# A change to a kernel

A Trainium2 kernel in raw Bass. Each change is traced through the code before it is run; then its result is given, and at the end why.

## The inputs

From the reference program:

~~~python
kernel_name = 'mk_perceiver_d2_seqx_r4_082b63'
~~~

The reference program's inputs, by name, type and shape:

~~~text
x: float32 [8, 64, 512]
ctx_2048: float32 [8, 1601, 512]
itok_BxS_0_1023: int32 [8, 64]
L0_xattn_W_kvc: float32 [512, 128]
L0_xattn_W_dq: float32 [512, 192]
L0_xattn_W_uq: float32 [192, 2048]
L0_xattn_W_qr: float32 [192, 1024]
L0_xattn_W_uk: float32 [128, 2048]
L0_xattn_W_kr: float32 [128, 64]
L0_xattn_W_uv: float32 [128, 2048]
L0_xattn_W_o: float32 [2048, 512]
L0_attn_Wq: float32 [512, 2048]
L0_attn_Wk: float32 [512, 2048]
L0_attn_Wv: float32 [512, 2048]
L0_attn_Wo: float32 [2048, 512]
L0_attn_lambda_init: float32 [16]
L0_ffn_w_gate_up: float32 [4096, 512]
L0_ffn_w_proj: float32 [512, 2048]
L1_xattn_decay: float32 []
L1_xattn_W_in: float32 [512, 512]
L1_xattn_b_in: float32 [512]
L1_xattn_W_out: float32 [512, 512]
L1_xattn_b_out: float32 [512]
L1_xattn_gamma: float32 [512]
L1_xattn_beta: float32 [512]
L1_attn_w_q: float32 [512, 512]
L1_attn_w_k: float32 [128, 512]
L1_attn_w_v: float32 [128, 512]
L1_attn_w_o: float32 [512, 512]
L1_attn_q_gain: float32 [16]
L1_ffn_SU_ug: float32 [512]
L1_ffn_SU_dp: float32 [2048]
L1_ffn_Wscale_ug: float32 [4096]
L1_ffn_Wscale_dp: float32 [512]
L1_ffn_W_up: float32 [2048, 512]
L1_ffn_W_gate: float32 [2048, 512]
L1_ffn_W_down: float32 [512, 2048]
~~~

## The kernel

This version passes the check below. Parts that the changes do not touch are left out, as marked.

~~~python
from contextlib import ExitStack
import numpy as np
import concourse.bass as bass
from concourse import mybir
F32 = mybir.dt.float32
F32R = mybir.dt.float32r
BF16 = mybir.dt.bfloat16
F16 = mybir.dt.float16
I32 = mybir.dt.int32
ALU = mybir.AluOpType
ACT = mybir.ActivationFunctionType
AX = mybir.AxisListType
P = 128
B, S, D = 8, 64, 512
# ... lines 15 to 17 left out
T = 1601
# ... lines 19 to 32 left out
        self.eng, self.sem, self.n, self.base = eng, sem, 0, 0
# ... lines 34 to 37 left out
    def wait(self, back=0):
        self.eng.wait_ge(self.sem, self.base + (self.n - back))
# ... lines 40 to 47 left out
def constants():
# ... lines 49 to 52 left out
    out["tok_base"] = ((tok // S) * T).reshape(M, P).T.astype(f)
# ... lines 54 to 59 left out
    ang = (np.arange(T, dtype=f)[:, None] * inv).astype(f)
    tab = np.concatenate([np.cos(ang), np.sin(ang)], axis=1).astype(f)
    out["k_rope"] = np.stack([tab[r:r + WIN].reshape(-1) for r in range(T - WIN + 1)])
    cos, sin = np.cos(ang[:S]).T.astype(f), np.sin(ang[:S]).T.astype(f)
# ... lines 64 to 71 left out
class Core:
    def __init__(self, nc, ctx, dram):
# ... lines 74 to 81 left out
        self.raw = [self.raw_all[:, k * 1024:(k + 1) * 1024] for k in range(4)]
# ... lines 83 to 87 left out
        self.bank = ctx.enter_context(nc.psum_tensor("banks", [P, 8, 512], F32))
# ... lines 89 to 101 left out
    def sb(self, name, shape, dt):
        return self.ctx.enter_context(self.nc.sbuf_tensor(name, shape, dt))
    def sem(self, name, keep=False):
        if self.recycled is None or keep:
            return self.ctx.enter_context(self.nc.semaphore(name))
        sem = self.recycle_scope.enter_context(self.nc.semaphore(name))
        self.recycled.append(sem.num)
        return sem
# ... lines 110 to 114 left out
    def split_high(self, act, k, n, cols=1024):
        act.wait_ge(self.raw_full[k], n * 32)
        self.nc.scalar.copy(self.wh[k][:, 0:cols], self.raw[k][:, 0:cols]).then_inc(self.split_hi[k], 1)
    def split_low(self, pool, k, n, cols=1024):
        pool.wait_ge(self.split_hi[k], n)
        self.nc.gpsimd.tensor_tensor(self.wl[k][:, 0:cols], self.raw[k][:, 0:cols],
# ... lines 121 to 123 left out
        sb = lambda n, shape, dt: scope.enter_context(core.nc.sbuf_tensor(f"{name}_{n}", shape, dt))
# ... lines 125 to 128 left out
class LayerNorm:
# ... lines 130 to 136 left out
    def vector(self, dve, ch):
# ... lines 138 to 145 left out
        nc.vector.tensor_scalar(c.std[:, 0, :], c.mv[:, :, 1], LN_EPS, None, ALU.add).then_inc(c.ln_var, 1)
# ... lines 147 to 168 left out
    def tensor(self, pe):
        c, nc, u = self.c, self.c.nc, self.u
        for m in range(M):
            pe.wait_ge(c.ln_xn, M * u + m + 1)
            if m >= 2:
                pe.wait_ge(c.ln_lo, M * self.t + m - 1)
            for k in range(C):
                ins = nc.tensor.transpose(c.bank[:, m % 2, k * P:(k + 1) * P], self.to.xn[:, m, k * P:(k + 1) * P],
                                          c.ident[:, :])
            ins.then_inc(c.ln_tr, 1)
class ContextSums:
    R, HALF = 12, 6
    def __init__(self, core):
        self.c = core
        self.rest = T - P * self.R
        self.meanT = core.sb("cs_meanT", [P, C, B], F32)
        self.uT = core.sb("cs_uT", [P, C, B], F32)
        self.dec = core.sb("cs_decay", [1, 4], F32)
        self.tot = core.sb("cs_tot", [1, 2, B], F32)
        self.ones8 = core.sb("cs_ones8", [1, B], F32)
        self.summary = core.sb("cs_summary", [B, D], F32)
        self.s_out = core.sem("cs_s_out")
        sem = lambda name: core.sem("cs_" + name)
# ... lines 192 to 197 stand in the diff
    def place_weights(self, scope):
        sb = lambda name, shape: scope.enter_context(self.c.nc.sbuf_tensor("cs_" + name, shape, F32))
# ... lines 200 to 206 stand in the diff
    def sync(self, sp):
# ... lines 208 to 215 stand in the diff
                sp.wait_ge(self.sum_done, b)
            sp.dma_start(self.tail[0:self.rest, 0:D], d["ctx_2048"][b * T + P * self.R:(b + 1) * T, :]).then_inc(self.tail_in, 16)
# ... lines 218 to 230 stand in the diff
        ch(v.reciprocal(dec[:, 3:4], dec[:, 2:3]))
        ch.wait()
        ch(v.tensor_tensor_scan(self.geo[:, 0, :], dec[:, 3:4].broadcast_to([1, T]), self.ones8[:, 0:1].broadcast_to([1, T]), 0.0, ALU.mult, ALU.add))
        ch.wait()
        v.tensor_copy(self.geo[:, 1, :], self.geo[:, 0, ::-1]).then_inc(self.geo_ok, 1)
        ch(v.tensor_reduce(self.tot[:, 0, 0:1], self.geo[:, 0, :], AX.X, ALU.add))
        ch.wait()
        v.tensor_scalar(self.tot[:, 1, :], self.tot[:, 0, 0:1].broadcast_to([1, B]), 1.0 / T, None, ALU.mult).then_inc(self.geo_ok, 1)
    def vector_columns(self, dve):
        c, v = self.c, self.c.nc.vector
# ... lines 241 to 246 stand in the diff
            dve.wait_ge(self.turned, b)
        self.c.nc.vector.tensor_copy(self.u, self.c.bank[0:2, 2, :]).then_inc(self.sum_out, 1)
    def vector_mean(self, dve):
        v = self.c.nc.vector
        turned = self.c.bank[:, 3, 0:C * B * 2].rearrange("p (c b n) -> p n c b", c=C, n=2)
        dve.wait_ge(self.turned, B)
        v.tensor_copy(self.uT[:, :, :], turned[:, 0, :, :]).then_inc(self.mean_ready, 1)
        v.tensor_copy(self.meanT[:, :, :], turned[:, 1, :, :]).then_inc(self.mean_ready, 1)
    def tensor_columns(self, pe):
        c, nc = self.c, self.c.nc
        pe.wait_ge(self.geo_ok, 1)
        for r in range(self.R):
            nc.tensor.matmul(c.bank[:, 3, r:r + 1], self.geo[:, 1, r:P * self.R:self.R], self.ones8[:, 0:1], start=True, stop=True)
        nc.tensor.matmul(c.bank[0:self.rest, 3, self.R:self.R + 1], self.geo[:, 1, P * self.R:T], self.ones8[:, 0:1], start=True, stop=True).then_inc(self.col_done, 1)
    def tensor_turn(self, pe, b):
        c, nc = self.c, self.c.nc
        pe.wait_ge(self.sum_out, b + 1)
        if b == 0:
            pe.wait_ge(self.col_ok, 2)
        for k in range(C):
# ... lines 267 to 284 stand in the diff
        sb = lambda name, shape: scope.enter_context(core.nc.sbuf_tensor("cy_" + name, shape, F32))
        self.w = [[core.raw[2 * n + e // 2][:, (e % 2) * D:(e % 2 + 1) * D] for e in range(C)] for n in range(2)]
        self.wT = [sb(f"wT{n}", [P, C, D]) for n in range(2)]
        self.bias = [sb(f"bias{n}", [1, D]) for n in range(2)]
        self.st = sb("state", [B, D])
        self.stT = sb("stateT", [P, C, B])
        self.in_, self.wt_done, self.wt_out, self.s_done = core.sem("cy_in"), core.sem("cy_wt_done"), core.sem("cy_wt_out"), core.sem("cy_s_done")
    def sync(self, sp):
        d = self.c.dram
        for n, name in enumerate(("in", "out")):
            sp.dma_start(self.bias[n][:, :], d["L1_xattn_b_" + name].unsqueeze(0)).then_inc(self.in_, 16)
            for e in range(C):
                sp.dma_start(self.w[n][e], d["L1_xattn_W_" + name][e * P:(e + 1) * P, :]).then_inc(self.in_, 16)
    def scalar(self, act):
        for n in range(2):
            for k in range(C):
                act.wait_ge(self.wt_done, C * n + k + 1)
                self.c.nc.scalar.copy(self.wT[n][:, k, :], self.c.bank[:, 4 + k % 2, :]).then_inc(self.wt_out, 1)
    def tensor_weights(self, pe):
        c, nc = self.c, self.c.nc
        pe.wait_ge(self.in_, 16 * 2 * (C + 1))
        for n in range(2):
            for k in range(C):
                if C * n + k >= 2:
                    pe.wait_ge(self.wt_out, C * n + k - 1)
                for e in range(C):
                    ins = nc.tensor.transpose(c.bank[:, 4 + k % 2, e * P:(e + 1) * P], self.w[n][e][:, k * P:(k + 1) * P], c.ident[:, :])
                ins.then_inc(self.wt_done, 1)
    def tensor(self, pe):
# ... lines 314 to 320 stand in the diff
        nc.tensor.matmul(c.bank[0:B, 7, :], cs.tot[:, 1, :], self.bias[0][:, :], start=False, stop=True).then_inc(self.s_done, 1)
        pe.wait_ge(cs.s_out, 1)
        for k in range(C):
            ins = nc.tensor.transpose(c.bank[:, 6, k * B:(k + 1) * B], self.st[:, k * P:(k + 1) * P], c.ident[0:B, 0:B])
        ins.then_inc(self.s_done, 1)
        pe.wait_ge(cs.s_out, 2)
        for k in range(C):
            nc.tensor.matmul(c.bank[0:B, 7, :], self.stT[:, k, :], self.wT[1][:, k, :], start=(k == 0), stop=False)
        nc.tensor.matmul(c.bank[0:B, 7, :], cs.ones8[:, :], self.bias[1][:, :], start=False, stop=True).then_inc(self.s_done, 1)
        pe.wait_ge(cs.s_out, 3)
    def vector(self, dve):
        c, v, cs = self.c, self.c.nc.vector, self.cs
        dve.wait_ge(self.s_done, 1)
        v.tensor_copy(self.st[:, :], c.bank[0:B, 7, :]).then_inc(cs.s_out, 1)
        dve.wait_ge(self.s_done, 2)
        v.tensor_copy(self.stT[:, :, :], c.bank[:, 6, 0:C * B].rearrange("p (c b) -> p c b", c=C)).then_inc(cs.s_out, 1)
        dve.wait_ge(self.s_done, 3)
        v.tensor_copy(cs.summary[:, :], c.bank[0:B, 7, :]).then_inc(cs.s_out, 1)
class SummaryAttention:
    def __init__(self, core, scope, cs):
        self.c, self.cs = core, cs
        self.to = Normed(core, scope, "sa", transposed=False)
        self.z = Normed(core, scope, "sa_z", transposed=False)
# ... lines 344 to 351 left out
    def gpsimd(self, pool):
        c = self.c
        pool.wait_ge(self.in_, 32)
        for m in range(M):
            pool.wait_ge(c.ln_xn, M * self.ln.u + m + 1)
            c.nc.gpsimd.tensor_tensor(c.x[:, m, :], c.x[:, m, :], self.gb[:, 1, :], ALU.add).then_inc(self.x_beta, 1)
    def tensor(self, pe):
        c, nc = self.c, self.c.nc
        pe.wait_ge(self.cs.s_out, 3)
        for m in range(M):
            nc.tensor.matmul(c.bank[:, m, :], c.onehot[:, m * P:(m + 1) * P], self.cs.summary[:, :], start=True, stop=True).then_inc(self.y_done, 1)
    def vector(self, dve, ch):
        c, v = self.c, self.c.nc.vector
        self.ln.vector(dve, ch)
        for m in range(M):
            dve.wait_ge(self.y_done, m + 1)
            dve.wait_ge(c.ln_xn, M * self.ln.u + m + 1)
            ch(v.tensor_tensor(self.to.xn[:, m, :], self.to.xn[:, m, :], c.bank[:, m, :], ALU.add))
# ... lines 370 to 377 left out
        for m in range(M):
            dve.wait_ge(self.x_beta, m + 1)
            v.tensor_tensor(c.x[:, m, :], c.x[:, m, :], z[:, m, :], ALU.add).then_inc(self.y_ok, 1)
class WindowAttention:
    G, TG = N // 8, 8
    R4 = 4
    KEYS = WIN * 8
    def __init__(self, core, scope, ctxsum):
        self.c, self.cs = core, ctxsum
        nc = core.nc
        sb = lambda scope: (lambda name, shape, dt: scope.enter_context(nc.sbuf_tensor("wa_" + name, shape, dt)))
# ... lines 389 to 423 left out
        with ExitStack() as two:
# ... lines 425 to 427 left out
            self.cs2 = a("cs", [P, 2, S], F32)
# ... lines 429 to 445 left out
        sem = lambda name: core.sem("wa_" + name)
# ... lines 447 to 449 left out
        self.t_done, self.t_hi, self.t_lo, self.kc_done, self.kc_out, self.kr_done = (
            sem("t_done"), sem("t_hi"), sem("t_lo"), sem("kc_done"), sem("kc_out"), sem("kr_done"))
# ... lines 452 to 468 left out
    def slot_v(self, k, i):
        return (0, self.f[0] + 2 + PAIRS + i) if k == 0 else (2, self.f[2] + 2 + PAIRS + i)
    def slot_y(self, k, i):
        return (3, self.f[3] + 1 + i) if k == 0 else (1, self.f[1] + 1 + PAIRS + i)
    def output_rounds(self, eng, body):
        for k in range(2):
            body(0, k, k)
        with eng.Fori(1, PAIRS // 2 - 1) as i:
            for k in range(2):
                body(i, k, 2 + k)
        for k in range(2):
            body(PAIRS // 2 - 1, k, PAIRS - 2 + k)
    def sync(self, sp):
        c, d, nc = self.c, self.c.dram, self.c.nc
        f = self.f
        with nc.allow_non_contiguous_dma(reason="512 ids"):
            sp.dma_start(self.segt[:, :], d["itok"].rearrange("(m p) -> p m", p=P)).then_inc(self.in_, 16)
            sp.dma_start(self.seg8[:, :], d["itok"].rearrange("(g t) -> t g", t=8)).then_inc(self.in_, 16)
        sp.dma_start(self.segb[:, :], d["itok"].unsqueeze(0).broadcast_to([B, N])).then_inc(self.in_, 16)
        for t, n in ((self.base, "tok_base"), (self.rep, "rep8"), (self.jrow, "jrow"), (self.bd, "own_token"), (self.wkr, "L0_xattn_W_kr")):
            sp.dma_start(t[:, :], d[n]).then_inc(self.in_, 16)
        c.fill(sp, 0, f[0] + 1, [(c.raw[0][:, 0:C * LAT].rearrange("p (c n) -> p c n", c=C),
# ... lines 491 to 505 stand in the diff
        with sp.Fori(1, PAIRS) as i:
            load(i)
        sp.wait_ge(self.cs.mean_ready, 2)
        def load2(i):
            for k in range(2):
                slot, n = self.slot_v(k, i)
                c.fill(sp, slot, n, [(c.raw[slot][:, 0:2 * HD], d["L0_xattn_W_uv"][:, bass.ds(i * 4 * HD + k * 2 * HD, 2 * HD)])])
                slot, n = self.slot_y(k, i)
                c.fill(sp, slot, n, [(c.raw[slot][:, :].rearrange("p (h n) -> p h n", h=2),
                                      d["L0_xattn_W_o"].rearrange("(h p) n -> p h n", p=P)[:, bass.ds(i * 4 + k * 2, 2), :])])
        load2(0)
        with sp.Fori(1, PAIRS // 2) as i:
            load2(i)
    def gpsimd(self, pool, ch):
        c, nc, d = self.c, self.c.nc, self.c.dram
        f = self.f
        self.cs.gpsimd(pool)
        pool.wait_ge(self.idx_ok, 2)
        ctx_rows = d["ctx_2048"]
        off = lambda k, m: bass.IndirectOffsetOnAxis(self.idx[:, k, m:m + 1].bitcast(mybir.dt.uint32), 0)
        def gather(m):
            if m >= 2:
                pool.wait_ge(self.t_done, 3 * (m - 1))
            for j in range(WIN):
                nc.gpsimd.indirect_dma_start(self.win[m % 2][:, j, :], None, ctx_rows, off(0, m), element_offset=j * D
                                             ).then_inc((self.win_in0, self.win_in1)[m % 2], 16)
        for m in range(2):
            gather(m)
            if m == 0:
                for k, w in ((0, C * LAT), (2, C * QC)):
                    c.split_low(pool, k, f[k] + 1, w)
# ... lines 537 to 542 stand in the diff
            pool.wait_ge(self.kr_out, 3 * m + 3)
            for a in range(2):
                ch(nc.gpsimd.tensor_tensor(t1, kr[:, :, a, :], tb[:, :, 0, :], ALU.mult))
                ch(nc.gpsimd.tensor_tensor(t2, kr[:, :, 1 - a, :], tb[:, :, 1, :], ALU.mult))
                ch.wait()
                if m:
                    pool.wait_ge(self.rt_done, 3 * m)
                nc.gpsimd.tensor_tensor(ro[:, :, a, :], t1, t2, ALU.add if a else ALU.subtract).then_inc(self.rot, 1)
# ... lines 551 to 556 stand in the diff
            if not last:
                for k, w in ((0, 4 * HD), (1, 4 * ROPE)):
                    c.split_low(pool, k, f[k] + (k == 0) + 2 + i, w)
            pool.wait_ge(self.qr_mul, 5 * i + 5)
            nc.gpsimd.tensor_tensor(self.t1[:, :], self.t1[:, :], self.t2[:, :], ALU.add).then_inc(self.qr_add, 1)
        with pool.Fori(0, PAIRS - 1) as i:
            queries(i, False)
        queries(PAIRS - 1, True)
        for k in range(2):
            c.split_low(pool, *self.slot_v(k, 0), 2 * HD)
        c.split_low(pool, *self.slot_y(0, 0))
        def outputs(i, k, n):
            if n < PAIRS - 2:
                c.split_low(pool, *self.slot_v(k, i + 1), 2 * HD)
            if n < PAIRS - 1:
                c.split_low(pool, *self.slot_y(1 - k, i + k))
        self.output_rounds(pool, outputs)
    def scalar(self, act):
        c, nc = self.c, self.c.nc
        f = self.f
        for k, w in ((0, C * LAT), (2, C * QC)):
            c.split_high(act, k, f[k] + 1, w)
        for n in range(2):
            act.wait_ge(self.qc_done, n + 1)
            nc.scalar.copy(self.qc[0][:, n, :], c.bank[:, 2 + n, :]).then_inc(self.qc_hi, 1)
        for u in range(M * 3):
            for j in range(3):
                act.wait_ge(self.t_done, u + 1) if j == 0 else None
                if u and j == 0:
                    act.wait_ge(self.kc_done, u)
# ... lines 587 to 629 left out
        R = self.G // 4
        for r in range(R + 2):
# ... lines 632 to 637 left out
            if r < R:
# ... lines 639 to 647 left out
        act.wait_ge(self.o_out, R)
# ... lines 649 to 674 left out
    def ids(self, dve, ch):
        c, nc, v = self.c, self.c.nc, self.c.nc.vector
        top = float(T - WIN)
# ... lines 678 to 681 left out
        ch(v.tensor_scalar(s[:, 1, :], s[:, 0, :], -float(WIN - 1), top, ALU.add, ALU.min))
# ... lines 683 to 686 left out
        ch(v.tensor_tensor(s[:, 1, :], s[:, 2, :], self.base[:, :], ALU.add))
# ... lines 688 to 691 left out
        v.tensor_scalar(self.seg8f[:, 1, :], self.seg8f[:, 0, :], -float(2 * WIN), float(T + 2 * WIN), ALU.max, ALU.min).then_inc(self.seg_f, 1)
    def masks(self, dve, ch):
        c, nc, v = self.c, self.c.nc, self.c.nc.vector
        top = float(T - WIN)
# ... lines 696 to 702 left out
        ch(v.scalar_tensor_tensor(self.corr[0:B, :], self.corr[0:B, :], float(T + WIN - 2), self.inv[:, :], ALU.is_gt, ALU.add))
# ... lines 704 to 706 left out
        ch(v.tensor_scalar(g[:, 1, :], g[:, 0, :], -float(WIN - 1), top, ALU.add, ALU.min))
# ... lines 708 to 712 left out
        ch(v.tensor_scalar(g[:, 4, :], g[:, 3, :], -float(WIN - 1), None, ALU.add))
        ch(v.tensor_scalar(g[:, 0, :], g[:, 3, :], 0.0, None, ALU.is_ge))
        ch.wait()
        ch(v.tensor_scalar(g[:, 1, :], g[:, 4, :], float(WIN - 1), None, ALU.is_le))
        ch.wait()
        ch(v.tensor_tensor(g[:, 5, :], g[:, 0, :], g[:, 1, :], ALU.mult))
        wide = lambda a: a.unsqueeze(2).broadcast_to([P, self.G, WIN])
        j = self.jrow[:, :].unsqueeze(1).broadcast_to([P, self.G, WIN])
        vt = self.kr[0][:, :, :].rearrange("p a b -> p (a b)").rearrange("p (g j) -> p g j", j=WIN)
        ch(v.tensor_tensor(self.vb[:, :, :], j, wide(g[:, 4, :]), ALU.is_ge))
        ch(v.tensor_tensor(vt, j, wide(g[:, 3, :]), ALU.is_le))
        ch.wait()
        ch(v.tensor_tensor(vt, self.vb[:, :, :], vt, ALU.mult))
        ch.wait()
        ch(v.tensor_scalar(self.vb[:, :, :], vt, -1.0, -NEG, ALU.add, ALU.mult))
    def vector(self, dve, ch):
        c, nc, v = self.c, self.c.nc, self.c.nc.vector
        f = self.f
        self.masks(dve, ch)
        self.cs.vector(dve, ch)
        for n in range(2):
            dve.wait_ge(self.qc_hi, n + 1)
            v.tensor_tensor(self.qc[1][:, n, :], c.bank[:, 2 + n, :], self.qc[0][:, n, :].bitcast(F32), ALU.subtract).then_inc(self.qc_lo, 1)
        for u in range(M * 3):
            for j in range(3):
# ... lines 738 to 752 stand in the diff
        dve.wait_ge(self.corr_done, 1)
        v.tensor_copy(self.corr[:, :], c.bank[:, 3, :]).then_inc(self.corr_out, 1)
        dve.wait_ge(self.cs_in, 32)
        def queries(i, first):
            for h in range(2):
                dve.wait_ge(self.qn_hi, 2 * i + h + 1)
                v.tensor_tensor(self.qn[1][h][:, :], c.bank[:, h, :], self.qn[0][h][:, :].bitcast(F32), ALU.subtract).then_inc(self.qn_lo, 1)
            dve.wait_ge(c.split_hi[2], f[2] + 2 + i)
            v.tensor_tensor(c.wl[2][:, 0:2 * LAT], c.bank[:, 3, 0:2 * LAT], c.wh[2][:, 0:2 * LAT].bitcast(F32), ALU.subtract).then_inc(c.split_lo[2], 1)
            dve.wait_ge(self.qr_done, i + 1)
            if not first:
                dve.wait_ge(self.qr_sum, 2 * i)
            by_pos = lambda a: a.rearrange("p (b s) -> p b s", s=S)
            tab = lambda a, rows: self.cs2[rows, a, :].unsqueeze(1).broadcast_to([rows.stop - rows.start, B, S])
            full = slice(0, P)
            v.tensor_tensor(by_pos(self.t1[:, :]), by_pos(c.bank[:, 2, :]), tab(0, full), ALU.mult).then_inc(self.qr_mul, 1)
            for q in range(4):
                src, dst = slice(q * 32, q * 32 + 32), slice((q ^ 1) * 32, (q ^ 1) * 32 + 32)
                v.tensor_tensor(by_pos(self.t2[dst, :]), by_pos(c.bank[src, 2, :]), tab(1, src), ALU.mult).then_inc(self.qr_mul, 1)
            dve.wait_ge(self.qa_done, 2 * i + 2)
            v.tensor_copy(self.qa[:, :, i * 2 + 1], c.bank[:, 5, :]).then_inc(self.qa_out, 1)
        queries(0, True)
        with dve.Fori(1, PAIRS) as i:
            queries(i, False)
        R = self.G // 4
        dve.wait_ge(self.qr_sum, 2 * PAIRS)
        for r in range(R + 2):
            if r < R:
# ... lines 781 to 784 left out
                ch(v.scalar_tensor_tensor(s[:, :, :], c.bank[:, r % 2, 0:4 * self.KEYS].rearrange("p (g k) -> p g k", g=4), X_SCALE,
                                          self.bd[:, :].unsqueeze(1).broadcast_to([P, 4, self.KEYS]), ALU.mult, ALU.add))
                ch.wait()
                by_key = s[:, :, :].rearrange("p g (j t) -> p (g j) t", t=8)
                ch(v.tensor_tensor(by_key, by_key, self.vb[:, g4, :].rearrange("p g j -> p (g j)").unsqueeze(2).broadcast_to([P, 4 * WIN, 8]), ALU.add))
# ... lines 790 to 793 left out
            if 1 <= r <= R:
                s, mx, g4 = self.s[(r - 1) % 3], self.mx[(r - 1) % 3], slice(4 * r - 4, 4 * r)
                dve.wait_ge(self.e_done, r)
                ch(v.tensor_reduce(mx[:, 1, :], s[:, :, :], AX.X, ALU.add))
# ... lines 798 to 803 left out
            if r >= 2:
                dve.wait_ge(self.o_done, r - 1)
                t0 = 32 * (r - 2)
                v.tensor_tensor(self.qa[:, t0:t0 + 32, :], c.bank[:, 6 + r % 2, :].rearrange("p (t h) -> p t h", h=H),
                                self.corr[:, t0:t0 + 32].unsqueeze(2).broadcast_to([P, 32, H]), ALU.add).then_inc(self.o_out, 1)
# ... lines 809 to 820 left out
        for m in range(M):
            dve.wait_ge(self.y_done, PAIRS + m)
            v.tensor_tensor(c.x[:, m, :], c.x[:, m, :], c.bank[:, 4 + m, :], ALU.add).then_inc(self.y_add, 1)
    def tensor(self, pe):
# ... lines 825 to 833 left out
        for n in range(2):
            cols = slice(n * 64, n * 64 + P)
            w = [t[:, 0:C * QC].rearrange("p (c n) -> p c n", c=C)[:, :, cols] for t in (c.wh[2], c.wl[2])]
            for j in range(C):
                ins = mm3(nc, c.bank[:, 2 + n, :], (w[0][:, j, :], w[1][:, j, :]), (self.to.xTh[:, j, :], self.to.xTl[:, j, :]), j == 0, j == C - 1)
            ins.then_inc(self.qc_done, 1)
        pe.wait_ge(c.split_lo[0], f[0] + 1)
        w = [t[:, 0:C * LAT].rearrange("p (c n) -> p c n", c=C) for t in (c.wh[0], c.wl[0])]
        def rope_turn(u):
            m, j0 = u // 3, 3 * (u % 3)
            pe.wait_ge(self.rot, 2 * m + 2)
            if u:
                pe.wait_ge(self.rt_out, u)
            for j in range(3):
                ins = nc.tensor.transpose(c.bank[0:ROPE, 7, j * P:(j + 1) * P], self.kr[3][:, j0 + j, :], c.ident[:, :])
            ins.then_inc(self.rt_done, 1)
        for u in range(M * 3):
            m, j0 = u // 3, 3 * (u % 3)
            if u % 3 == 0:
                pe.wait_ge((self.win_in0, self.win_in1)[m % 2], 16 * WIN * (m // 2 + 1))
            for j in range(3):
                if u:
                    pe.wait_ge(self.t_lo, 3 * (u - 1) + j + 1)
# ... lines 857 to 864 stand in the diff
            for j in range(C):
                ins = mm3(nc, c.bank[:, 0, 0:3 * P], (w[0][:, j, :], w[1][:, j, :]), (self.cT[0][:, j, :], self.cT[1][:, j, :]), j == 0, j == C - 1)
            ins.then_inc(self.kc_done, 1)
            if u == 0:
# ... lines 869 to 875 stand in the diff
            for j in range(3):
                ins = nc.tensor.matmul(c.bank[:, 1, j * ROPE:(j + 1) * ROPE], self.kst[:, j, :], self.wkr[:, :], start=True, stop=True)
            ins.then_inc(self.kr_done, 1)
            if 2 <= u <= B + 1:
                self.cs.tensor_turn(pe, u - 2)
            if u >= 3:
                rope_turn(u - 3)
        for u in range(M * 3 - 3, M * 3):
            rope_turn(u)
        pe.wait_ge(self.cs.mean_ready, 2)
        pe.wait_ge(self.qc_lo, 2)
        for j in range(C):
            for part in w:
                ins = nc.tensor.matmul(c.bank[0:B, 2, 0:LAT], self.cs.meanT[:, j, :], part[:, j, :].bitcast(F32),
                                       start=(j == 0 and part is w[0]), stop=(j == C - 1 and part is w[1]))
        ins.then_inc(self.cm_done, 1)
        pe.wait_ge(self.cm_out, 1)
        pe.wait_ge(self.inv_ok, 1)
        nc.tensor.matmul(c.bank[:, 3, :], self.cm[:, :], self.inv[:, :], start=True, stop=True).then_inc(self.corr_done, 1)
        pe.wait_ge(self.corr_out, 1)
        pe.wait_ge(self.kc_out, M * 3)
        def queries(i, first):
            for k, w_, done in ((0, 2 * HD, self.qn_done), (1, 2 * ROPE, self.qr_done)):
# ... lines 899 to 909 left out
            for h in range(2):
                ins = nc.tensor.transpose(c.bank[:, 3, h * LAT:(h + 1) * LAT], c.raw[2][:, h * HD:(h + 1) * HD], c.ident[:, :])
# ... lines 912 to 922 left out
        R = self.G // 4
# ... lines 924 to 926 left out
        for r in range(R + 2):
# ... lines 928 to 934 left out
            if r < R:
# ... lines 936 to 978 left out
        pe.wait_ge(self.o_out, R)
        values(0, 0, 0)
        self.output_rounds(pe, outputs)
class DiffAttention:
    def __init__(self, core, scope, ternary):
        self.c, self.tw = core, ternary
        nc = core.nc
        sb = lambda name, shape, dt: scope.enter_context(nc.sbuf_tensor(name, shape, dt))
# ... lines 987 to 996 left out
        self.at = [sb(f"da_at{h}", [P, M, P], F32) for h in range(2)]
# ... lines 998 to 1001 left out
        sem = lambda name: core.sem("da_" + name)
# ... lines 1003 to 1022 left out
    def sync(self, sp):
# ... lines 1024 to 1028 left out
        def load(i, k):
            if k < 3:
                src = ws[k][:, :, bass.ds(i * 2 * HD, 2 * HD)]
                c.fill(sp, k, self.f[k] + 1 + i, [(c.raw[k].rearrange("p (c n) -> p c n", c=C), src)])
            else:
                c.fill(sp, k, self.f[k] + 1 + i, [(c.raw[k].rearrange("p (h n) -> p h n", h=2), wo[:, bass.ds(i * 2, 2), :])])
        for k in range(4):
            load(0, k)
        self.tw.load(sp, 0, 0, True, True)
        def round_(i, n):
            if self.cast(n) is not None:
                self.tw.load(sp, i, 1, self.cast(n), n == 0)
            if n < PAIRS - 1:
                for k in range(3):
                    load(i + 1, k)
                if self.cast(n + 1) is not None:
                    self.tw.load(sp, i + 1, 0, self.cast(n + 1), False)
                load(i + 1, 3)
# ... lines 1047 to 1064 left out
    def scalar(self, act):
# ... lines 1066 to 1070 left out
        def round_(i, n):
# ... lines 1072 to 1103 left out
            for h in range(2):
                act.wait_ge(self.at_done, 2 * i + h + 1)
                nc.scalar.copy(self.at[h][:, :, :], c.bank[:, 2 + 2 * h, :].rearrange("p (m q) -> p m q", m=M)).then_inc(self.at_out, 1)
# ... lines 1107 to 1118 left out
    def vector(self, dve, ch):
# ... lines 1120 to 1122 left out
        ch(v.tensor_scalar(self.lam[:, 2, :], self.lam[:, 1, :], 1.0, None, ALU.add))
# ... lines 1124 to 1129 left out
        def add_out(i):
            for m in range(M):
                dve.wait_ge(self.y_done, M * i + m + 1)
                v.tensor_tensor(c.x[:, m, :], c.x[:, m, :], c.bank[:, (0, 1, 6, 7)[m], :], ALU.add).then_inc(self.y_add, 1)
        def round_(i, n):
# ... lines 1135 to 1140 left out
            for h in range(2):
# ... lines 1142 to 1144 left out
                for p in range(2):
                    rows, keys = slice(p * S, (p + 1) * S), slice(p * S, (p + 1) * S)
                    ch(v.scalar_tensor_tensor(s[rows, :, :], sc[rows, :, keys], A_SCALE,
                                              self.mask[rows, :].unsqueeze(1).broadcast_to([S, 8, S]), ALU.mult, ALU.add))
# ... lines 1149 to 1152 left out
            for h in range(2):
                e, r = self.e[h], self.r[h]
                dve.wait_ge(self.e_done, 2 * i + h + 1)
                ch(v.tensor_reduce(r[:, 0, :], e[:, :, :], AX.X, ALU.add))
# ... lines 1157 to 1165 left out
                for p in range(2):
                    rows = slice(p * S, (p + 1) * S)
                    v.tensor_tensor(self.a[h][rows, :, p * S:(p + 1) * S], e[rows, 0:M, :], e[rows, M:2 * M, :], ALU.add).then_inc(self.a_done, 1)
# ... lines 1169 to 1177 left out
        ch.per = 24
# ... lines 1179 to 1184 left out
    def tensor(self, pe):
# ... lines 1186 to 1203 left out
        def round_(i, n):
            first, turned = n == 0, self.cast(n - 1)
            self.bank_free = lambda pe, m: pe.wait_ge(self.v_out, 4 * i + 3 + m)
            for k in range(2):
                pe.wait_ge(c.split_lo[k], self.f[k] + 1 + i)
                for h in range(2):
                    if k == 1:
                        pe.wait_ge(self.q_out, 2 * i + h + 1)
                    elif not first:
# ... lines 1213 to 1222 left out
            for h in range(2):
# ... lines 1224 to 1227 left out
                for half in range(2):
                    for m in range(M):
                        rows, cols = slice(half * 64, half * 64 + 64), slice(m * P, (m + 1) * P)
                        ins = nc.tensor.matmul(c.bank[:, 2 + 2 * h + half, cols], self.q[rows, h, cols], self.k[rows, h, cols],
# ... lines 1232 to 1255 left out
            for h in range(2):
                pe.wait_ge(self.at_out, 2 * i + h + 1)
                for m in range(M):
                    ins = nc.tensor.matmul(c.bank[:, 3 + 2 * h, m * P:(m + 1) * P], self.v[:, m, h * HD:(h + 1) * HD], self.at[h][:, m, :],
# ... lines 1260 to 1273 left out
class Int8Weights:
# ... lines 1275 to 1280 left out
        sb = lambda name, shape, dt=F32: keep.enter_context(core.nc.sbuf_tensor("iw_" + name, shape, dt))
# ... lines 1282 to 1286 left out
        sem = lambda name: core.sem("iw_" + name)
# ... lines 1288 to 1298 left out
    def vector(self, dve, ch):
# ... lines 1300 to 1302 left out
        for t in range(self.WT):
            ch(v.tensor_scalar(w[:, t, :], w[:, t, :], self.wsc[:, 2, t:t + 1], G, ALU.mult, ALU.add))
# ... lines 1305 to 1340 left out
class TernaryWeights:
    STEPS = 2 * F0 // 512 + C
    GR = 2048 // GROUP
    def __init__(self, core, keep, scope):
        self.c = core
        nc = core.nc
        sb = lambda name, shape, dt, s=scope: s.enter_context(nc.sbuf_tensor("tw_" + name, shape, dt))
# ... lines 1348 to 1353 left out
        self.raw = sb("raw", [P, 2048], F32)
# ... lines 1355 to 1361 left out
        sem = lambda name: core.sem("tw_" + name)
        self.raw_in = sem("raw_in")
        self.cast, self.hat_ok, self.d_ok, self.q_ok, self.t_done, self.t_out = (sem(n) for n in ("cast", "hat", "d", "q", "t_done", "t_out"))
    def load(self, sp, i, j, rows, first):
        d, s = self.c.dram, i * 2 + j
        if j or not first:
            sp.wait_ge(self.cast, 3 * s - 2)
        if rows:
            for q in range(4):
                src = d["L0_ffn_w_gate_up"][bass.ds(s * 512 + q * P, P), :]
                sp.dma_start(self.raw[:, q * D:(q + 1) * D], src).then_inc(self.raw_in, 16)
        else:
            for q in range(4):
                src = d["L0_ffn_w_proj"][bass.ds((s - (self.STEPS - C)) * P, P), q * D:(q + 1) * D]
                sp.dma_start(self.raw[:, q * D:(q + 1) * D], src).then_inc(self.raw_in, 16)
    def scalar(self, act, i, j, first, part):
        nc, s = self.c.nc, i * 2 + j
        if part == 0:
# ... lines 1380 to 1382 left out
            nc.scalar.copy(self.w[j][:, :], self.raw[:, :]).then_inc(self.cast, 1)
        elif part == 1:
# ... lines 1385 to 1388 left out
    def vector(self, dve, ch, i, j, first):
# ... lines 1390 to 1393 left out
        ch(v.tensor_reduce(self.sum[:, 0, :], by(self.ab[j][:, :]), AX.X, ALU.add))
# ... lines 1395 to 1406 left out
    def gpsimd(self, pool, i, j, first):
# ... lines 1408 to 1414 left out
        g.tensor_tensor(self.q[j][:, :], self.w[j][:, :], a, ALU.add).then_inc(self.q_ok, 1)
    def tensor(self, pe, i, j, rows, first, banks):
# ... lines 1417 to 1419 left out
        for h in range(2):
# ... lines 1421 to 1423 left out
            for k in range(8):
                if rows:
                    at = (k % 4) * D + (2 * h + k // 4) * P
                else:
                    at = (8 * h + k) * P
                ins = nc.tensor.transpose(out[:, k * P:(k + 1) * P], q[:, at:at + P], self.c.identb[:, :])
            ins.then_inc(self.t_done, 1)
    def out(self, act, i, j, rows, banks):
        c, nc, s = self.c, self.c.nc, i * 2 + j
        for h in range(2):
            act.wait_ge(self.t_done, 2 * s + h + 1)
            src = c.bank[:, banks[h], :].bitcast(BF16)
            if rows:
# ... lines 1437 to 1441 left out
class TernaryFFN:
    def __init__(self, core, scope, weights, sums):
# ... lines 1444 to 1446 left out
        sb = lambda name, shape, dt=F32: scope.enter_context(nc.sbuf_tensor("ff_" + name, shape, dt))
# ... lines 1448 to 1452 left out
        self.acc = sb("acc", [P, N])
# ... lines 1454 to 1458 left out
        self.g_done, self.u_done, self.e_ok, self.h_ok, self.sq_ok, self.acc_ok = (
# ... lines 1460 to 1464 left out
    def gpsimd(self, pool):
        nc = self.c.nc
        nc.gpsimd.memset(self.acc[:, :], 0.0).then_inc(self.fixed, 1)
# ... lines 1468 to 1470 left out
        def square(i, k, first=False):
            pool.wait_ge(self.sq_ok, 2 * i + k + 1)
            if k or not first:
                pool.wait_ge(self.acc_ok, 2 * i + k)
            nc.gpsimd.tensor_tensor(self.acc[:, :], self.acc[:, :], self.sq[k][:, :], ALU.add).then_inc(self.acc_ok, 1)
# ... lines 1476 to 1483 left out
    def scalar(self, act):
        c, nc = self.c, self.c.nc
        self.ln.scalar(act)
        def round_(i, first):
# ... lines 1488 to 1492 left out
            for k in range(2):
                act.wait_ge(self.h_ok, 2 * i + k + 1)
                if not first:
                    act.wait_ge(self.acc_ok, 2 * i - 1 + k)
# ... lines 1497 to 1509 left out
    def vector(self, dve, ch):
# ... lines 1511 to 1523 left out
        v.tensor_scalar(self.inv[:, 0, :], c.bank[:, 0, 0:M], 1.0 / F0, BF16_EPS32, ALU.mult, ALU.add).then_inc(self.var, 1)
# ... lines 1525 to 1528 left out
        for m in range(M):
            v.scalar_tensor_tensor(c.x[:, m, :], c.bank[:, 4 + m, :], self.inv[:, 2, m:m + 1], c.x[:, m, :], ALU.mult, ALU.add).then_inc(self.y_ok, 1)
    def tensor(self, pe):
# ... lines 1532 to 1558 left out
        pe.wait_ge(self.acc_ok, FT)
        for m in range(M):
            ins = nc.tensor.matmul(c.bank[:, 0, m:m + 1], self.acc[:, m * P:(m + 1) * P], self.ones[:, :], start=True, stop=True)
        ins.then_inc(self.ss_done, 1)
class Int8Attention:
    NH, KVH, W = 16, 4, 32
    QKV = Int8Weights.QKV
    EPS = float(np.finfo(np.float32).eps)
    def __init__(self, core, scope, weights):
# ... lines 1568 to 1570 left out
        def sb(name, shape, dt=F32, s=scope):
            return s.enter_context(nc.sbuf_tensor("ia_" + name, shape, dt))
        NH, W, NB = self.NH, self.W, self.NH + self.KVH
# ... lines 1574 to 1630 left out
    def scalar(self, act):
# ... lines 1632 to 1650 left out
        def exponentials(m):
            act.wait_ge(self.s_sub, m + 1)
            for p in range(2):
                rows = slice(p * S, (p + 1) * S)
                nc.scalar.activation(self.a[rows, :, p * S:(p + 1) * S], self.s[rows, :, :], ACT.Exp).then_inc(self.e_done, 1)
# ... lines 1656 to 1668 left out
    def vector(self, dve, ch):
# ... lines 1670 to 1675 left out
        for m in range(M):
            ch(v.tensor_scalar(x[:, m, :], x[:, m, :], self.asc[:, 2, m:m + 1], G, ALU.mult, ALU.add))
# ... lines 1678 to 1693 left out
        v.tensor_scalar(self.ss[:, 2, :, :], self.ss[:, 0, :, :], 1.0 / W, self.EPS, ALU.mult, ALU.add).then_inc(self.var, 1)
# ... lines 1695 to 1705 left out
        for m in range(M):
# ... lines 1707 to 1716 left out
            for a, op in ((0, ALU.add), (1, ALU.subtract)):
# ... lines 1718 to 1720 left out
        def scores(m):
            for p in range(2):
                rows = slice(p * S, (p + 1) * S)
# ... lines 1724 to 1726 left out
                src = c.bank[rows, 0:4, :].rearrange("q b (h k) -> q (b h) k", h=4)[:, :, p * S:(p + 1) * S]
                v.tensor_tensor(self.s[rows, :, :], src, self.mask[rows, :].unsqueeze(1).broadcast_to([S, NH, S]), ALU.add).then_inc(self.s_in, 1)
# ... lines 1729 to 1732 left out
        def outputs(m):
# ... lines 1734 to 1745 left out
            ch(v.tensor_scalar(self.y[:, :], self.y[:, :], ysc[:, 2, :], G, ALU.mult, ALU.add))
# ... lines 1747 to 1758 left out
    def head_sums(self, dve, m):
        NB = self.NH + self.KVH
        dve.wait_ge(self.sq_ok, m + 1)
        self.c.nc.vector.tensor_reduce(self.ss[:, 0, m, :], self.sq[:, :].rearrange("p (h w) -> p h w", h=NB), AX.X, ALU.add).then_inc(self.var, 1)
    def add_out(self, dve, ch, m):
# ... lines 1764 to 1767 left out
        v.tensor_tensor(c.x[:, m, :], c.x[:, m, :], self.t[:, :], ALU.add).then_inc(self.y_ok, 1)
    def tensor(self, pe):
# ... lines 1770 to 1794 left out
        def scores(m):
# ... lines 1796 to 1800 left out
            for g in range(4):
                for k in range(C):
                    rows = slice(g * W, (g + 1) * W)
                    ins = nc.tensor.matmul(c.bank[:, g, k * P:(k + 1) * P], self.qkT[rows, m, k, :], self.qkT[rows, m, C + k, :], start=True, stop=True)
# ... lines 1805 to 1838 left out
class DownWeights:
    def __init__(self, core, scope):
        self.c = core
        sb = lambda name, shape: scope.enter_context(core.nc.sbuf_tensor("dw_" + name, shape, F32))
# ... lines 1843 to 1849 left out
    def gpsimd(self, pool, ch, e):
# ... lines 1851 to 1854 left out
        for n in range(4):
# ... lines 1856 to 1859 left out
            ch(g.tensor_tensor(dst[:, :, 0, :], src[:, :, 0, :], src[:, :, 1, :], ALU.add))
# ... lines 1861 to 1864 left out
class HadamardFFN:
    def __init__(self, core, scope, down):
        self.c, self.dw = core, down
        nc = core.nc
        sb = lambda name, shape, dt=F32: scope.enter_context(nc.sbuf_tensor("hf_" + name, shape, dt))
# ... lines 1870 to 1873 left out
        self.raw = [sb(f"raw{n}", [P, 2 * D]) for n in range(2)]
# ... lines 1875 to 1888 left out
        sem = lambda name: core.sem("hf_" + name)
# ... lines 1890 to 1901 left out
    def sync(self, sp):
# ... lines 1903 to 1908 left out
        def load(i, k, first):
            if not first:
                sp.wait_ge(self.wt_done, 2 * i - 1 + k)
            for n, name in enumerate(("L1_ffn_W_up", "L1_ffn_W_gate")):
                sp.dma_start(self.raw[k][:, n * D:(n + 1) * D], d[name][bass.ds(i * 2 * P + k * P, P), :]).then_inc(self.raw_in[k], 16)
        for k in range(2):
            load(0, k, True)
        with sp.Fori(1, FT // 2) as i:
            for k in range(2):
                load(i, k, False)
# ... lines 1919 to 1982 left out
    def vector(self, dve, ch):
# ... lines 1984 to 2035 left out
        for m in range(M):
# ... lines 2037 to 2040 left out
            v.tensor_tensor(c.x[:, m, :], c.x[:, m, :], self.t[m % 2][:, :], ALU.add).then_inc(self.y_ok, 1)
    def tensor(self, pe):
# ... lines 2043 to 2060 left out
        def turn(t, uses, k, first):
# ... lines 2062 to 2064 left out
            for n in range(2):
                for j in range(C):
                    ins = nc.tensor.transpose(c.bank[:, n, j * P:(j + 1) * P], self.raw[k][:, n * D + j * P:n * D + (j + 1) * P], c.ident[:, :])
# ... lines 2068 to 2237 left out
def kernel(**inputs):
# ... lines 2239 to 2243 left out
    data["ctx_2048"] = data["ctx_2048"].reshape(B * T, D)
# ... lines 2245 to 2253 left out
~~~

## The check

Each version is built for the chip and then run in the instruction-level simulator with its race detector on. The run must end, and the outputs must be finite and agree with the reference within bounds. A version can fail by a data race, a semaphore race, a deadlock, NaN or inf, wrong values, a read of memory that it has not written, or a refusal by the build. The simulator fills memory that was never written with NaN and refuses most reads of bytes that still belong to an earlier tile.

## Change 1, to the kernel above

~~~diff
--- before.py
+++ after.py
@@ -192,6 +192,7 @@
         self.in_, self.dec_e, self.geo_ok, self.col_done, self.col_ok = sem("in"), sem("dec_e"), sem("geo"), sem("col_done"), sem("col_ok")
         self.rows_in = [sem(f"rows_in{n}") for n in range(2)]
         self.tail_in, self.rows_used, self.sum_done, self.sum_out = sem("tail_in"), sem("rows_used"), sem("sum_done"), sem("sum_out")
+        self.acc_ok, self.acc_plain_ok, self.plain_step = sem("acc_ok"), sem("acc_plain_ok"), sem("plain_step")
         self.turned, self.mean_ready, self.memsets = sem("turned"), sem("mean_ready"), sem("memsets")
     def place_rows(self, scope):
         self.rows = [scope.enter_context(self.c.nc.sbuf_tensor(f"cs_rows{n}", [P, self.HALF, D], F32)) for n in range(2)]
@@ -200,7 +201,8 @@
         self.geo = sb("geo", [1, 2, T])
     def place_rest(self, scope):
         sb = lambda name, shape: scope.enter_context(self.c.nc.sbuf_tensor("cs_" + name, shape, F32))
-        self.col = sb("col", [P, self.R + 1, 2])
+        self.col = sb("col", [P, self.R + 3, 2])
+        self.acc, self.acc_plain = self.c.raw[1][:, 0:D], self.c.raw[1][:, D:2 * D]
         self.tail, self.u = self.c.raw[3], self.c.raw[3][0:2, D:2 * D]
     def sync_decay(self, sp):
         sp.dma_start(self.dec[:, 0:1], self.c.dram["L1_xattn_decay"]).then_inc(self.in_, 16)
@@ -208,8 +210,11 @@
         d = self.c.dram
         for b in range(B):
             for h in range(2):
-                if b:
-                    sp.wait_ge(self.rows_used, 2 * b + h - 1)
+                if b and h:
+                    sp.wait_ge(self.rows_used, b)
+                elif b:
+                    sp.wait_ge(self.acc_ok, b)
+                    sp.wait_ge(self.acc_plain_ok, b)
                 src = d["ctx_2048"][b * T:b * T + P * self.R, :].rearrange("(p r) k -> p r k", p=P)
                 sp.dma_start(self.rows[h][:, :, :], src[:, h * self.HALF:(h + 1) * self.HALF, :]).then_inc(self.rows_in[h], 16)
             if b:
@@ -218,13 +223,25 @@
     def gpsimd(self, pool):
         nc = self.c.nc
         nc.gpsimd.memset(self.ones8[:, :], 1.0).then_inc(self.memsets, 1)
-        nc.gpsimd.memset(self.col[:, :, 1], 1.0 / T).then_inc(self.memsets, 1)
+        R = self.R
+        for at, n, which, value in ((0, R + 1, 1, 1.0 / T), (R + 1, 1, 0, 1.0), (R + 1, 1, 1, 0.0), (R + 2, 1, 0, 0.0), (R + 2, 1, 1, 1.0 / T)):
+            nc.gpsimd.memset(self.col[:, at:at + n, which], value).then_inc(self.memsets, 1)
+    def gpsimd_sum(self, pool, b):
+        g, rows, acc = self.c.nc.gpsimd, self.rows[0], self.acc_plain
+        pool.wait_ge(self.rows_in[0], 16 * (b + 1))
+        if b:
+            pool.wait_ge(self.sum_done, b)
+        for r in range(1, self.HALF):
+            if r > 1:
+                pool.wait_ge(self.plain_step, (self.HALF - 2) * b + r - 1)
+            g.tensor_tensor(acc, rows[:, 0, :] if r == 1 else acc, rows[:, r, :], ALU.add).then_inc(
+                self.acc_plain_ok if r == self.HALF - 1 else self.plain_step, 1)
     def scalar(self, act):
         act.wait_ge(self.in_, 16)
         self.c.nc.scalar.activation(self.dec[:, 1:2], self.dec[:, 0:1], ACT.Exp, scale=-1.0).then_inc(self.dec_e, 1)
     def vector(self, dve, ch):
         c, v, dec = self.c, self.c.nc.vector, self.dec
-        dve.wait_ge(self.memsets, 2)
+        dve.wait_ge(self.memsets, 6)
         dve.wait_ge(self.dec_e, 1)
         ch(v.tensor_scalar(dec[:, 2:3], dec[:, 1:2], 1.0, None, ALU.add))
         ch.wait()
@@ -241,6 +258,16 @@
         dve.wait_ge(self.col_done, 1)
         v.tensor_scalar(self.col[:, 0:self.R, 0], c.bank[:, 3, 0:self.R], 1.0 / T, None, ALU.mult).then_inc(self.col_ok, 1)
         v.tensor_scalar(self.col[0:self.rest, self.R:, 0], c.bank[0:self.rest, 3, self.R:self.R + 1], 1.0 / T, None, ALU.mult).then_inc(self.col_ok, 1)
+    def vector_rows(self, dve, ch, b):
+        v, rows, acc = self.c.nc.vector, self.rows[0], self.acc
+        dve.wait_ge(self.rows_in[0], 16 * (b + 1))
+        if b == 0:
+            dve.wait_ge(self.col_ok, 2)
+        ch(v.tensor_scalar(acc, rows[:, 0, :], self.col[:, 0, 0:1], None, ALU.mult))
+        for r in range(1, self.HALF):
+            ch.wait()
+            ins = v.scalar_tensor_tensor(acc, rows[:, r, :], self.col[:, r, 0:1], acc, ALU.mult, ALU.add)
+            ins.then_inc(self.acc_ok, 1) if r == self.HALF - 1 else ch(ins)
     def vector_sum(self, dve, b):
         dve.wait_ge(self.sum_done, b + 1)
         if b:
@@ -267,18 +294,23 @@
             at = (k * B + b) * 2
             ins = nc.tensor.transpose(c.bank[:, 3, at:at + 2], self.u[:, k * P:(k + 1) * P], c.ident[0:2, 0:2])
         ins.then_inc(self.turned, 1)
-    def tensor_sum(self, pe, b, h):
+    def tensor_rows(self, pe, b):
         c, nc = self.c, self.c.nc
         out = c.bank[0:2, 2, :]
-        if h == 0:
-            pe.wait_ge(self.sum_out, b) if b else pe.wait_ge(self.col_ok, 2)
-        pe.wait_ge(self.rows_in[h], 16 * (b + 1))
+        pe.wait_ge(self.sum_out, b) if b else pe.wait_ge(self.col_ok, 2)
+        pe.wait_ge(self.rows_in[1], 16 * (b + 1))
         for r in range(self.HALF):
-            ins = nc.tensor.matmul(out, self.col[:, h * self.HALF + r, :], self.rows[h][:, r, :], start=(h == 0 and r == 0), stop=False)
+            ins = nc.tensor.matmul(out, self.col[:, self.HALF + r, :], self.rows[1][:, r, :], start=(r == 0), stop=False)
         ins.then_inc(self.rows_used, 1)
-        if h:
-            pe.wait_ge(self.tail_in, 16 * (b + 1))
-            nc.tensor.matmul(out, self.col[0:self.rest, self.R, :], self.tail[0:self.rest, 0:D], start=False, stop=True).then_inc(self.sum_done, 1)
+    def tensor_sum(self, pe, b):
+        c, nc = self.c, self.c.nc
+        out = c.bank[0:2, 2, :]
+        pe.wait_ge(self.tail_in, 16 * (b + 1))
+        nc.tensor.matmul(out, self.col[0:self.rest, self.R, :], self.tail[0:self.rest, 0:D], start=False, stop=False)
+        pe.wait_ge(self.acc_ok, b + 1)
+        nc.tensor.matmul(out, self.col[:, self.R + 1, :], self.acc, start=False, stop=False)
+        pe.wait_ge(self.acc_plain_ok, b + 1)
+        nc.tensor.matmul(out, self.col[:, self.R + 2, :], self.acc_plain, start=False, stop=True).then_inc(self.sum_done, 1)
 class ContextSummary:
     def __init__(self, core, scope, sums):
         self.c, self.cs = core, sums
@@ -314,7 +346,7 @@
         c, nc, cs = self.c, self.c.nc, self.cs
         pe.wait_ge(cs.mean_ready, 2)
         pe.wait_ge(cs.geo_ok, 2)
-        pe.wait_ge(cs.memsets, 2)
+        pe.wait_ge(cs.memsets, 6)
         pe.wait_ge(self.wt_out, 2 * C)
         for k in range(C):
             nc.tensor.matmul(c.bank[0:B, 7, :], cs.uT[:, k, :], self.wT[0][:, k, :], start=(k == 0), stop=False)
@@ -491,15 +523,21 @@
                                   d["L0_xattn_W_kvc"].rearrange("(c p) n -> p c n", p=P))])
         c.fill(sp, 2, f[2] + 1, [(c.raw[2][:, 0:C * QC].rearrange("p (c n) -> p c n", c=C),
                                   d["L0_xattn_W_dq"].rearrange("(c p) n -> p c n", p=P))])
-        def load(i):
+        def load(i, slots=(0, 1)):
             for k, name, w in ((0, "L0_xattn_W_uq", 2 * HD), (1, "L0_xattn_W_qr", 2 * ROPE)):
+                if k not in slots:
+                    continue
                 src = d[name][:, bass.ds(i * w, w)]
                 c.fill(sp, k, f[k] + (k == 0) + 1 + i, [(c.raw[k][:, 0:w], src[0:P, :]), (c.raw[k][:, w:2 * w], src[QC - P:QC, :])])
+            if 0 not in slots:
+                return
             c.fill(sp, 2, f[2] + 2 + i, [(c.raw[2][:, 0:2 * HD], d["L0_xattn_W_uk"][:, bass.ds(i * 2 * HD, 2 * HD)])])
         self.cs.sync_decay(sp)
-        load(0)
+        load(0, (0,))
         sp.wait_ge(self.qc_done, 2)
         self.cs.sync(sp)
+        sp.wait_ge(self.cs.sum_done, B)
+        load(0, (1,))
         sp.wait_ge(self.rt_out, M * 3)
         sp.dma_start(self.cs2[:, 0, :], d["q_cos"]).then_inc(self.cs_in, 16)
         sp.dma_start(self.cs2[:, 1, :], d["q_sin"]).then_inc(self.cs_in, 16)
@@ -537,6 +575,8 @@
         for m in range(M):
             nc.gpsimd.indirect_dma_start(self.tab[:, m, :, :].rearrange("p j r -> p (j r)"), None, d["k_rope"], off(1, m)).then_inc(self.tab_in, 16)
         pool.wait_ge(self.tab_in, 16 * M)
+        for b in range(2):
+            self.cs.gpsimd_sum(pool, b)
         for m in range(M):
             kr, ro, tb = (t.rearrange("p j (a r) -> p j a r", a=2) for t in (self.kr[0][:, :, :], self.kr[3][:, :, :], self.tab[:, m, :, :]))
             t1, t2 = self.kr[1][:, :, :], self.kr[2][:, :, :]
@@ -551,6 +591,8 @@
                 pool.wait_ge(self.rot, 2 * m + a + 1)
             if m + 2 < M:
                 gather(m + 2)
+                for b in range(2 + 3 * m, 5 + 3 * m):
+                    self.cs.gpsimd_sum(pool, b)
         for k, w in ((0, 4 * HD), (1, 4 * ROPE)):
             c.split_low(pool, k, f[k] + (k == 0) + 1, w)
         def queries(i, last):
@@ -738,15 +780,17 @@
                 dve.wait_ge(self.t_hi, 3 * u + j + 1)
                 v.tensor_tensor(self.cT[1][:, :, j * P:(j + 1) * P], c.bank[:, 4 + j, :].rearrange("p (c t) -> p c t", c=C),
                                 self.cT[0][:, :, j * P:(j + 1) * P].bitcast(F32), ALU.subtract).then_inc(self.t_lo, 1)
-            dve.wait_ge(self.kc_done, u + 1)
             if u:
                 dve.wait_ge(self.kr_done, u)
                 dve.wait_ge(self.kc_out, u)
+            if 2 <= u <= B + 1:
+                self.cs.vector_sum(dve, u - 2)
+            dve.wait_ge(self.kc_done, u + 1)
             v.tensor_copy(self.kst[:, :, :], c.bank[:, 0, 0:3 * P].rearrange("p (j t) -> p j t", j=3)).then_inc(self.kst_out, 1)
             if u == 0:
                 self.cs.vector_columns(dve)
             if 1 <= u <= B:
-                self.cs.vector_sum(dve, u - 1)
+                self.cs.vector_rows(dve, ch, u - 1)
         self.cs.vector_mean(dve)
         dve.wait_ge(self.cm_done, 1)
         v.tensor_copy(self.cm[:, :], c.bank[0:B, 2, 0:LAT]).then_inc(self.cm_out, 1)
@@ -857,8 +901,8 @@
                 for k in range(C):
                     ins = nc.tensor.transpose(c.bank[:, 4 + j, k * P:(k + 1) * P], self.win[m % 2][:, j0 + j, k * P:(k + 1) * P], c.ident[:, :])
             ins.then_inc(self.t_done, 1)
-            if 1 <= u <= B:
-                self.cs.tensor_sum(pe, u - 1, 0)
+            if 2 <= u <= B + 1:
+                self.cs.tensor_sum(pe, u - 2)
             pe.wait_ge(self.t_lo, 3 * u + 3)
             if u:
                 pe.wait_ge(self.kst_out, u)
@@ -869,7 +913,7 @@
                 pe.wait_ge(self.qc_lo, 2)
                 self.cs.tensor_columns(pe)
             if 1 <= u <= B:
-                self.cs.tensor_sum(pe, u - 1, 1)
+                self.cs.tensor_rows(pe, u - 1)
             pe.wait_ge(self.kst_out, u + 1)
             if u:
                 pe.wait_ge(self.kr_out, u)
~~~

### Trace

1. The hunks in order.
   - Semaphores `acc_ok`, `acc_plain_ok`, `plain_step` are added.
   - `self.col` grows from `[P, R + 1, 2]` to `[P, R + 3, 2]`. `acc` and `acc_plain` are the two halves of `raw[1]`.
   - `sync`: the reload of `rows[0]` waits on the two acc semaphores, and that of `rows[1]` on `rows_used`.
   - `gpsimd`: six memsets in total instead of two. New `gpsimd_sum`. The waits become `memsets` 6.
   - New `vector_rows` on DVE.
   - `tensor_rows` and `tensor_sum` replace the two-half sum, all in bank 2, partitions 0:2.
   - `ContextSummary.tensor`: `memsets` 6.
   - `WindowAttention.sync`: the slot 1 part of `load(0)` is moved behind `sum_done` 8.
   - Pool: `gpsimd_sum` for batches 0 and 1 ahead of the rope loop, then three batches after each of m=0 and m=1.
   - DVE: `vector_sum(u-2)` moves ahead of `kc_done`; `vector_rows(u-1)` comes at the end.
   - PE: `tensor_sum(u-2)` follows the window transposes; `tensor_rows(u-1)` follows `kc_done`.

2. Is each matrix column written before it is read? R=12, HALF=6, rest = 1601 - 1536 = 65. `col` now has indices 0..14. The memsets are `ones8`, then (0..12, which 1), (13, 1.0), (13, 0.0), (14, 0.0), (14, 1/T). That is 1 + 5 = 6, agreeing with `dve.wait_ge(self.memsets, 6)`. Column 13 is meant as [1, 0], so that `acc` feeds output row 0. Column 14 is meant as [0, 1/T], so that `acc_plain` feeds row 1.

3. Who else writes `col`? `vector_columns` does, and two of its lines stand as unchanged context:
   `v.tensor_scalar(self.col[0:self.R ...` in the form `self.col[:, 0:self.R, 0]` from `c.bank[:, 3, 0:self.R]`, which is 128 x 12 on both sides; and
   `v.tensor_scalar(self.col[0:self.rest, self.R:, 0], c.bank[0:self.rest, 3, self.R:self.R + 1], 1.0 / T, None, ALU.mult)`.
   The open slice `self.R:` had length 13 - 12 = 1 before. With 15 columns it has length 15 - 12 = 3. The output is now [65, 3] and the input remains [65, 1].

4. What follows from [65, 3] against [65, 1]? The input is not broadcast, while other places in this kernel write `.broadcast_to(...)` whenever the input is narrower, such as `self.tot[:, 0, 0:1].broadcast_to([1, B])`. The Trainium skill's page on DVE scalar operands and write accounting says that a program which writes fewer elements than the destination pattern promises hangs. So the instruction as written is not a valid elementwise operation: 1 element per partition in, 3 promised. A builder that compares operand shapes refuses it. If it went through with a silent broadcast, column 13 row weights and column 14 row weights on partitions 0:65 would be overwritten by the tail weight, since the DVE writes after `memsets` 6. Then `acc` would enter row 0 with a wrong weight and `acc_plain` would leak into row 0, giving wrong values. Neither path is correct.

5. Do the reloads and accumulators hold otherwise? In `vector_rows`, the first op is `ch(...)`, each later op follows `ch.wait()`, and the r=5 op increments `acc_ok`. So `acc_ok` b covers all of DVE's reads of `rows[0]` for batch b-1. DVE overwrites `acc` for batch b at u=b+1, after `vector_sum(b-1)` in the same trip waited `sum_done` b, which follows the PE read. Pool waits `sum_done` b itself. These close.

6. Is the `plain_step` count right? r=1..4 increment it, four per batch, and r=5 increments `acc_plain_ok`. For batch 0, r=2 waits 1 and r=5 waits 4. For batch 7, r=2 waits 29 and r=5 waits 32. The counts agree, and these waits also order the Pool instructions among themselves.

7. Could Pool and PE wait on each other? `gpsimd_sum(1)` needs `sum_done` 1, issued by PE at u=2 from `acc_ok` 1 (DVE at u=1) and `acc_plain_ok` 1 (`gpsimd_sum(0)`). PE's first need of rope is `rope_turn(0)` at u=3, so batch 1 completes in Pool first. After m=0 Pool does batches 2, 3, 4; batch 4 waits `sum_done` 4, from PE at u=5, whose `rope_turn(2)` needs only `rot` 2. `gather(2)` is issued before those sums, so u=6 has its window. After m=1, batch 7 waits `sum_done` 7 from u=8; `rope_turn(5)` needs `rot` 4, already given, and `gather(3)` has been issued. No cycle appears in the printed lines.

8. Do PE and DVE cross? At u=2 PE gives `sum_done` 1 after the transposes. DVE does `vector_sum(0)` before waiting `kc_done` 3, and PE gives that before waiting `sum_out` 1 in `tensor_rows(1)`. At u=9 `tensor_sum(7)` and `vector_sum(7)` end the eight batches. Closed.

9. Is the bank 2 group intact? `tensor_rows` starts it with `start=(r == 0)`. It stays open to the next trip, while transposes use banks 4 to 6 and kc, kr, rope and turns use 0, 1, 7 and 3. The skill's PSUM page limits the clearing to the written bank, so the partial sum survives. `vector_sum` reads after `sum_done`, and the next start waits `sum_out`.

10. Is `raw[1]` free? The fill of slot 1 is issued after `sum_done` 8, which follows the last reads of both halves. The ACT lines that consume slot 1 are left out; nothing printed asks for it before the rope loop ends. Matmul operands `self.acc` and `self.acc_plain` are fp32 SBUF [128, 512], filling one bank's width, and Pool touches only SBUF. Legal.

11. Weighing: synchronisation, buffer reuse and the accumulation group close. The remaining fault is certain and met while the program is being built: `self.col[0:self.rest, self.R:, 0]` became three wide while its PSUM input is one wide. The forecast is a refusal over the operand shapes. The runner-up is wrong values, if the builder lets the mismatch through and the simulator broadcasts the one column over columns 13 and 14.

Verdict before the run: the build refuses it (chance of passing: 4 in 100).

### Result

The version was refused by the build.

~~~text
AssertionError: tensor_scalar free size mismatch: AP[0] has 3 elements per partition, AP[1] has 1 elements per partition
  line 2247, in build: @block.vector
  line 2253, in _: window.vector(dve, ch)
  line 791, in vector: self.cs.vector_columns(dve)
  line 260, in vector_columns: v.tensor_scalar(self.col[0:self.rest, self.R:, 0], c.bank[0:self.rest, 3, self.R:self.R + 1], 1.0 / T, None, ALU.mult).then_inc(self.col_ok, 1)
~~~

## Trying a fix

Steps 3 and 4 already found this fault. The message's 3 elements are the open slice `self.R:` of `self.col`, now 15 columns long, and its 1 element is the column `self.R:self.R + 1` of bank 3. Closing the slice at `self.R + 1` restores one against one.

~~~diff
--- before.py
+++ after.py
@@ -258,5 +258,5 @@
         dve.wait_ge(self.col_done, 1)
         v.tensor_scalar(self.col[:, 0:self.R, 0], c.bank[:, 3, 0:self.R], 1.0 / T, None, ALU.mult).then_inc(self.col_ok, 1)
-        v.tensor_scalar(self.col[0:self.rest, self.R:, 0], c.bank[0:self.rest, 3, self.R:self.R + 1], 1.0 / T, None, ALU.mult).then_inc(self.col_ok, 1)
+        v.tensor_scalar(self.col[0:self.rest, self.R:self.R + 1, 0], c.bank[0:self.rest, 3, self.R:self.R + 1], 1.0 / T, None, ALU.mult).then_inc(self.col_ok, 1)
     def vector_rows(self, dve, ch, b):
         v, rows, acc = self.c.nc.vector, self.rows[0], self.acc
~~~

The output becomes one element per partition, as is the input, and columns 13 and 14 keep the values of the Pool memsets. No count or space changes. The risk is a second fault hidden by the refusal: a race on the halves of `raw[1]`, an unordered access to `rows[0]`, or a deadlock in left-out lines. The printed waits cover these, so a pass is likelier than not. Chance of passing: 77 in 100.

The patched version passed the check.

The pass confirms that bounding the slice removes the refusal and that the rest of the change, kept whole, holds in the simulator with its race detector on; the patched version was not run on a chip. The patch cures the fault: the tail weight goes to column 12 alone. It adds no wait and gives up no overlap and no part of the change. No other open slice on that axis stands in the printed lines.

## Why change 1 failed

The rule that decides the case comes from the build's message: the output and the tensor input of a `tensor_scalar` must have the same number of elements per partition, and the builder stretches neither. Before the change nothing in the line itself bounded the output slice; it was protected only by the axis ending at index 12, the tail column.

The trace in hindsight. Steps 3 and 4 decided it: the first counted the slice on both sides of the change, and the second named the refusal over operand shapes. The memset total of 6 and the `plain_step` waits 1, 4, 29 and 32 recount correctly.

The wrong-values branch in step 4 was a hedge; the message closes it. Step 10 rested in part on left-out lines for the use of slot 1. The refused program was never run, so the findings on ordering in steps 5 to 9 were open until the patched version passed. It differs from the traced code in that one slice, so its pass bears them out in the simulator.

To carry over. When a tensor's axis is lengthened, look up every open-ended slice on that axis, including those on unchanged lines, and recount its length against the other operand of the instruction.
